# A change to a kernel

A Trainium2 kernel in raw Bass. Each change is traced through the code before it is run; then its result is given, and at the end why.

## The inputs

The reference program's inputs, by name, type and shape:

~~~text
x: float32 [4, 512, 256]
ctx_768: float32 [4, 64, 192]
L0_attn_Wq: float32 [256, 256]
L0_attn_Wk: float32 [256, 256]
L0_attn_Wv: float32 [256, 256]
L0_attn_Wo: float32 [256, 256]
L0_xattn_Wq: float32 [256, 1024]
L0_xattn_Wk: float32 [192, 1024]
L0_xattn_Wv: float32 [192, 1024]
L0_xattn_Wo: float32 [1024, 256]
L0_xattn_bo: float32 [256]
L0_ffn_router_w: float32 [8, 256]
L0_ffn_router_b: float32 [8]
L0_ffn_experts_inter: float32 [7, 256, 1024]
L0_ffn_experts_out: float32 [7, 1024, 256]
L1_attn_Wq: float32 [256, 256]
L1_attn_bq: float32 [256]
L1_attn_Wk: float32 [256, 256]
L1_attn_bk: float32 [256]
L1_attn_Wv: float32 [256, 256]
L1_attn_bv: float32 [256]
L1_attn_Wo: float32 [256, 256]
L1_attn_bo: float32 [256]
L1_xattn_Wq: float32 [256, 256]
L1_xattn_bq: float32 [256]
L1_xattn_Wkv: float32 [512, 192]
L1_xattn_bkv: float32 [512]
L1_xattn_Wo: float32 [256, 256]
L1_xattn_bo: float32 [256]
L1_ffn_wg: float32 [256, 8]
L1_ffn_w1: float32 [8, 256, 1024]
L1_ffn_b1: float32 [8, 1024]
L1_ffn_w2: float32 [8, 1024, 256]
L1_ffn_b2: float32 [8, 256]
L2_attn_W_in: float32 [1024, 256]
L2_attn_conv_w: float32 [512, 1, 4]
L2_attn_conv_b: float32 [512]
L2_attn_W_x: float32 [33, 512]
L2_attn_W_dt: float32 [512, 1]
L2_attn_b_dt: float32 [512]
L2_attn_A_log: float32 [16]
L2_attn_D_param: float32 [512]
L2_attn_W_out: float32 [256, 512]
L2_attn_ln_g: float32 [512]
L2_attn_ln_b: float32 [512]
L2_xattn_g_x: float32 [256]
L2_xattn_b_x: float32 [256]
L2_xattn_g_c: float32 [192]
L2_xattn_b_c: float32 [192]
L2_xattn_Wq: float32 [256, 1024]
L2_xattn_Wk: float32 [192, 1024]
L2_xattn_Wv: float32 [192, 1024]
L2_xattn_Wo: float32 [1024, 256]
L2_ffn_w_gate: float32 [768, 256]
L2_ffn_w_up: float32 [768, 256]
L2_ffn_w_down: float32 [256, 768]
L3_attn_A: float32 [64, 64]
L3_attn_B: float32 [64, 256]
L3_attn_C: float32 [256, 64]
L3_attn_gamma: float32 [256]
L3_attn_beta: float32 [256]
L3_xattn_Wq: float32 [256, 256]
L3_xattn_bq: float32 [256]
L3_xattn_Wk: float32 [192, 256]
L3_xattn_bk: float32 [256]
L3_xattn_Wv: float32 [192, 256]
L3_xattn_bv: float32 [256]
L3_xattn_Wo: float32 [256, 256]
L3_xattn_bo: float32 [256]
L3_ffn_w_gate: float32 [256, 8]
L3_ffn_w_expert: float32 [256, 256]
L3_ffn_b_expert: float32 [256]
~~~

## The kernel

This version passes the check below. Parts that the changes do not touch are left out, as marked.

~~~python
from contextlib import ExitStack
import concourse.bass as bass
from concourse import mybir
F32 = mybir.dt.float32
BF16 = mybir.dt.bfloat16
I32 = mybir.dt.int32
U32 = mybir.dt.uint32
ACT = mybir.ActivationFunctionType
ALU = mybir.AluOpType
AX = mybir.AxisListType.X
P = 128
BATCH, SEQ, DM = 4, 512, 256
TOK = BATCH * SEQ
TILES = TOK // P
QT = SEQ // P
KC = DM // P
HEADS = 16
BANK = 512
NBLK = TOK // BANK
LN_EPS = 1e-5
class Scope:
# ... lines 22 to 28 left out
    def __exit__(self, *a):
# ... lines 30 to 32 left out
        elif self.sems:
# ... lines 34 to 36 left out
    def sb(self, name, shape, dt=F32):
        return self.stack.enter_context(self.nc.sbuf_tensor(f"{self.prefix}_{name}", list(shape), dt))
    def ps(self, name, shape, dt=F32):
        return self.stack.enter_context(self.nc.psum_tensor(f"{self.prefix}_{name}", list(shape), dt))
    def sem(self, name):
        self.sems.append(self.nc.alloc_semaphore(f"{self.prefix}_{name}"))
        return self.sems[-1]
    def block(self):
        return self.nc.Block()
class Chain:
    def __init__(self, eng, sem, base=0):
        self.eng, self.sem, self.base, self.n = eng, sem, base, 0
    def step(self, ins):
        self.n += 1
        ins.then_inc(self.sem, 1)
        self.eng.wait_ge(self.sem, self.base + self.n)
def setup_constants(nc, S, c):
    c["ident"] = S.sb("ident", [P, P])
    c["ones"] = S.sb("ones", [P, P])
    made = S.sem("const_made")
    with S.block() as block:
        @block.gpsimd
        def _(pool):
            nc.gpsimd.memset(c["ident"][:], 0.0).then_inc(made, 1)
            nc.gpsimd.memset(c["ones"][:], 1.0).then_inc(made, 1)
            pool.wait_ge(made, 2)
            nc.gpsimd.affine_select(out=c["ident"][:], in_=c["ident"][:], compare_op=ALU.not_equal, fill=1.0,
                                    base=0, pattern=[[-1, P]], channel_multiplier=1).then_inc(made, 1)
            pool.wait_ge(made, 3)
# ... lines 66 to 74 left out
def issue_loads(nc, block, loads, loaded):
    @block.sync
    def _(sp):
        for dst, src in loads[0::2]:
            sp.dma_start(dst, src).then_inc(loaded[0], 16)
        if loads:
            sp.wait_ge(loaded[0], 16 * len(loads[0::2]))
    def from_act(act):
        for dst, src in loads[1::2]:
            act.dma_start(dst, src).then_inc(loaded[1], 16)
    return from_act
def turn_blocks(nc, pe, groups, pt, ident, loads, loaded, tr_ready, copied):
# ... lines 87 to 91 left out
    for g, group in enumerate(groups):
        if g >= WBANKS:
            n = len(copied)
            pe.wait_ge(copied[g % n], (g - WBANKS) // n + 1)
        for j, (dst, src) in enumerate(group):
            r, n = src.shape[0], src.shape[1]
            ins = nc.tensor.transpose(pt[0:n, g % WBANKS, j, 0:r], src, ident[0:r, 0:r])
        ins.then_inc(tr_ready, 1)
def copy_blocks(eng, copy, groups, pt, tr_ready, copied, first, stride):
    for g in range(first, len(groups), stride):
        eng.wait_ge(tr_ready, g + 1)
        for j, (dst, src) in enumerate(groups[g]):
# ... lines 104 to 109 stand in the diff
    groups = [jobs[j:j + 4] for j in range(0, len(jobs), 4)]
    if "norm" in c:
        normalise(nc, c, *c.pop("norm"), loads, groups)
        return
    with Scope(nc, name) as T:
        pt = T.ps("wt", [P, WBANKS, 4, P])
        loaded, tr_ready = [T.sem("loaded_sp"), T.sem("loaded_act")], T.sem("tr_ready")
        copied = [T.sem("act_copied"), T.sem("dve_copied")]
        with T.block() as block:
            from_act = issue_loads(nc, block, loads, loaded)
            @block.tensor
            def _(pe):
                turn_blocks(nc, pe, groups, pt, c["ident"], loads, loaded, tr_ready, copied)
            @block.scalar
            def _(act):
                from_act(act)
                copy_blocks(act, nc.scalar.copy, groups, pt, tr_ready, copied[0], 0, 2)
                if loads[1::2]:
                    act.wait_ge(loaded[1], 16 * len(loads[1::2]))
            @block.vector
            def _(dve):
                copy_blocks(dve, nc.vector.tensor_copy, groups, pt, tr_ready, copied[1], 1, 2)
def normalise(nc, c, name, affine, loads, groups):
    x, xn, xnT, ident = c["x"], c["xn"], c["xnT"], c["ident"]
    rounds = 1 if affine is None else 2
    with Scope(nc, name) as S:
# ... lines 136 to 141 left out
        var_ready, std_ready, step = S.sem("var_ready"), S.sem("std_ready"), S.sem("step")
# ... lines 143 to 146 left out
        with S.block() as block:
            from_act = issue_loads(nc, block, loads, loaded)
            def copy_turned(eng, copy, half):
                for g in range(half, TILES // 2, 2):
                    eng.wait_ge(tr_ready, g + 1)
                    for kc in range(KC):
                        ins = copy(xnT[:, kc, g * 2 * P:(g + 1) * 2 * P], pt[:, g % 4, 2 * kc:2 * kc + 2, :])
                    ins.then_inc(tr_copied[half], 1)
            @block.vector
            def _(dve):
                ch = Chain(dve, step)
                for r in range(rounds):
                    src = x if r == 0 else xn
# ... lines 160 to 173 left out
                if affine:
# ... lines 175 to 177 left out
                    nc.vector.tensor_tensor(xn[:], xn[:], gb[:, None, 1, :].to_broadcast([P, TILES, DM]), ALU.add).then_inc(xn_ready, TILES)
# ... lines 179 to 200 left out
HD = DM // HEADS
GH = 4
HP = 32
# ... lines 204 to 219 left out
def self_attention(nc, name, c, wts, given, window):
    x, xn, xnT = c["x"], c["xn"], c["xnT"]
# ... lines 222 to 228 left out
    W = SPAN if window else SEQ
# ... lines 230 to 235 left out
    with Scope(nc, name) as S:
# ... lines 237 to 239 left out
        wo = S.sb("wo", [P, KC, DM])
        bqk = S.sb("bqk", [P, 2 * KC]) if given else None
        bvb = S.sb("bvb", [P, DM]) if given else None
        bob = S.sb("bob", [P, DM]) if given else None
        with Scope(nc, name + "w") as R:
            loads, jobs = [], []
# ... lines 246 to 271 left out
        rden = S.sb("rden", [P, 2, QT, GH])
        o_n = S.sb("o_n", [P, 2, QT, DM])
        onT = S.sb("onT", [P, KC, SEQ])
        pT = xn[:].rearrange("p t n -> p (t n)").rearrange("p (u w) -> p u w", w=SEQ)
        s1, s2 = S.ps("s1", [P, 3, BANK]), S.ps("s2", [P, 2, BANK])
        o_ps = S.ps("o_ps", [P, BANK])
        m_ps = S.ps("m_ps", [P, 2, BANK])
        A, B = Bank(S, "bank_a"), Bank(S, "bank_b")
# ... lines 280 to 373 left out
                        ins = nc.tensor.transpose(m_ps[:, 1, q * P:(q + 1) * P], o_raw[:, s % 2, q * P:(q + 1) * P], c["ident"][:])
# ... lines 375 to 380 left out
                            ins = nc.tensor.transpose(m_ps[:, at, q * P:(q + 1) * P], o_n[:, b % 2, q, k * P:(k + 1) * P], c["ident"][:])
# ... lines 382 to 488 left out
                def add(b):
                    for half, (bank, at) in enumerate(((A, 0), (B, 1))):
                        dve.wait_ge(bank.ready, y_at[b, half])
                        tiles = x[:, b * QT + 2 * half:b * QT + 2 * half + 2, :]
                        V.tensor_tensor(tiles, tiles, m_ps[:, at, :].rearrange("p (t n) -> p t n", n=DM), ALU.add).then_inc(bank.free, 1)
                V.tensor_copy(identb[:], c["ident"][:]).then_inc(cleared, 1)
# ... lines 495 to 557 left out
                def copy_out(s):
                    act.wait_ge(pv_done, (s + 1) * QT)
                    if s >= 2:
                        act.wait_ge(B.ready, turn_at[s - 2])
                    E.copy(o_raw[:, s % 2, :], o_ps[:]).then_inc(o_copied, 1)
# ... lines 563 to 685 left out
CTX, CD = 64, 192
CTOK = BATCH * CTX
CT = CTOK // P
CK = ((0, P), (P, CD - P))
HK = HEADS * CTX
def cross_attention(nc, name, c, wts, dh, out_in=False, norm_ctx=False, clamp=None):
    x, xnT, ident, ones = c["x"], c["xnT"], c["ident"], c["ones"]
    inner = HEADS * dh
    NC = inner // P
    HC = P // dh
    bq, bo = wts.get("bq"), wts.get("bo")
    kv_biased = "bk" in wts or "bkv" in wts
    with Scope(nc, name) as S:
# ... lines 699 to 702 left out
        bob = S.sb("bob", [P, DM]) if bo is not None else None
        guarded = clamp is not None
        flag = S.sb("flag", [P, 1], I32) if guarded else None
        with Scope(nc, name + "p") as W:
            wqT = W.sb("wqT", [P, NC, DM])
            wo = W.sb("wo", [P, NC, DM])
            wkv = W.sb("wkv", [P, 2, 2, inner])
            ctxT = W.sb("ctxT", [P, 2, CTOK])
            kvT = W.sb("kvT", [P, 2, NC, CTOK])
            ctx = W.sb("ctx", [P, CT, CD])
            heads = W.sb("heads", [P, HC])
# ... lines 714 to 716 left out
            made = W.sem("made")
# ... lines 718 to 732 left out
                    rawo = R.sb("rawo", [P, KC, DM])
# ... lines 734 to 776 left out
                    step, var_ready, std_ready = R.sem("step"), R.sem("var_ready"), R.sem("std_ready")
# ... lines 778 to 793 left out
                        def _(act):
                            act.wait_ge(var_ready, 1)
                            nc.scalar.activation(tmp[:], tmp[:], ACT.Sqrt).then_inc(std_ready, 1)
# ... lines 797 to 822 left out
            with Scope(nc, name + "g") as R:
# ... lines 824 to 831 left out
                    sums, isnan = R.sb("sums", [P, 2 * BATCH + 1]), R.sb("isnan", [P, 2 * BATCH + 1])
# ... lines 833 to 842 left out
                with R.block() as block:
                    @block.gpsimd
                    def _(pool):
                        for b in range(BATCH):
                            if b >= 2:
                                pool.wait_ge(vo_ready, b - 1)
                            diagonal(nc.gpsimd, b, 1).then_inc(v_diag_ready, 1)
# ... lines 850 to 915 left out
                    def _(act):
                        for b in range(BATCH):
                            act.wait_ge(vo_ready, b + 1)
                            nc.scalar.copy(vo[:, b].rearrange("p j n -> p (j n)"), vo_ps[:].rearrange("p a b n -> p (a b n)")).then_inc(vo_copied, 1)
                            if guarded:
# ... lines 921 to 924 left out
                                nc.scalar.activation(junk[:], qk[:, b].rearrange("p k n -> p (k n)"), ACT.Identity,
                                                     accum_out=sums[:, b:b + 1]).then_inc(summed, 1)
                                act.wait_ge(summed, 2 * b + 1)
                                nc.scalar.activation(junk[0:1, 0:HK], brow[0:1, b, :], ACT.Identity,
                                                     accum_out=sums[0:1, BATCH + b:BATCH + b + 1]).then_inc(summed, 1)
        s_ps = S.ps("s_ps", [P, 2, HK])
        t_ps = S.ps("t_ps", [P, HK])
        y_ps = S.ps("y_ps", [P, BANK])
        x_now = S.sb("x_now", [P, QT, KC, P])
        shifted = S.sb("shifted", [P, 2, HEADS, CTX])
        probs = S.sb("probs", [P, 2, HEADS, CTX])
        probsT = S.sb("probsT", [P, 2, HK])
        negmax = S.sb("negmax", [P, 2, HEADS])
# ... lines 938 to 954 left out
        def run(eng, program, if_nan=False):
# ... lines 956 to 958 left out
            found = eng.value_load(flag[0:1, 0:1], min_val=0, max_val=1)
            with eng.If(found != 0 if if_nan else found == 0):
                program()
        with S.block() as block:
# ... lines 963 to 978 left out
            def _(pe):
                def program():
                    pe.sem_inc(pT_ready, 2)
                    def scores(b, q, t):
# ... lines 983 to 1011 left out
            def _(dve):
                def program():
                    dve.sem_inc(y_added, 1)
                    dve.sem_inc(shifted_ready, 2)
                    SHIFT_STEPS = 1 + (clamp is not None)
                    def shift(b, q, t):
                        ch = Chain(dve, shift_step, t * SHIFT_STEPS)
                        dve.wait_ge(scores_ready, t + 1)
                        src = s_ps[:, q % 2].rearrange("p (h k) -> p h k", k=CTX)
                        if clamp:
                            ch.step(nc.vector.tensor_scalar(clamped[:, q % 2], src, clamp, -clamp, ALU.min, ALU.max))
                            src = clamped[:, q % 2]
# ... lines 1024 to 1026 left out
                        nc.vector.tensor_tensor(shifted[:, q % 2], src, negmax[:, q % 2, :, None].to_broadcast([P, HEADS, CTX]),
                                                ALU.add).then_inc(shifted_ready, 1)
                    def finish(b, q, t):
                        dve.wait_ge(exp_ready, t + 1)
                        Chain(dve, finish_step, t).step(nc.vector.tensor_reduce(rsum[:, q % 2], shifted[:, q % 2], AX, ALU.add))
                        nc.vector.reciprocal(rsum[:, q % 2], rsum[:, q % 2]).then_inc(sum_ready, 1)
                    def body(b, q, t, left):
# ... lines 1034 to 1039 left out
                        dve.wait_ge(y_ready, t + 1)
                        nc.vector.tensor_tensor(x[:, t, :], x[:, t, :], y_ps[:, 0:DM], ALU.add).then_inc(y_added, 1)
# ... lines 1042 to 1047 left out
            def _(act):
                def program():
                    act.sem_inc(pT_copied, 1)
                    def exp(b, q, t):
                        act.wait_ge(shifted_ready, t + 3)
                        nc.scalar.activation(shifted[:, q % 2], shifted[:, q % 2], ACT.Exp).then_inc(exp_ready, 1)
                    def body(b, q, t, left):
                        act.wait_ge(pT_ready, t + 3)
                        nc.scalar.copy(probsT[:, q % 2], t_ps[:]).then_inc(pT_copied, 1)
# ... lines 1057 to 1061 left out
                run(act, program)
        if guarded:
            share = S.sb("share", [P, P])
            share_ready, mean_ready, mean_added, bias_added = (S.sem(n) for n in ("share_ready", "mean_ready", "mean_added", "bias_added"))
            with S.block() as block:
                @block.tensor
                def _(pe):
                    def program():
                        pe.wait_ge(share_ready, 1)
                        for b in range(BATCH):
                            if b:
                                pe.wait_ge(mean_added, b)
                            for j in range(HK // P):
                                ins = nc.tensor.matmul(y_ps[:, 0:DM], share[:], vo[:, b, j, :], start=j == 0, stop=j == HK // P - 1)
                            ins.then_inc(mean_ready, 1)
                    run(pe, program, True)
                @block.vector
                def _(dve):
                    def program():
                        nc.vector.memset(share[:], 1.0 / CTX).then_inc(share_ready, 1)
                        nc.vector.tensor_tensor(x[:], x[:], bob[:, None, :].to_broadcast([P, TILES, DM]), ALU.add).then_inc(bias_added, 1)
                        dve.wait_ge(bias_added, 1)
                        for b in range(BATCH):
# ... lines 1085 to 1090 stand in the diff
def route(nc, S, name, c, gate_w, gate_b, transposed, choices, capacity, dropped_expert=None):
    xnT, ident, ones = c["xnT"], c["ident"], c["ones"]
    T3 = [P, TILES, NE]
    res = {n: [S.sb(f"{n}{j}", [P, TILES]) for j in range(choices)] for n in ("weight", "keep", "slot")}
    with Scope(nc, name) as R:
        wg = R.sb("wg", [P, KC, NE])
        loads, jobs = [], []
        if transposed:
            raw = R.sb("raw", [NE, DM])
            loads.append((raw[:], gate_w))
            jobs = [(wg[:, k, :], raw[:, k * P:(k + 1) * P]) for k in range(KC)]
        else:
            loads.append((wg[:], gate_w.rearrange("(k p) e -> p k e", p=P)))
        bias = None
        if gate_b is not None:
            bias = R.sb("bias", [P, NE])
            loads.append((bias[:], gate_b[None, :].to_broadcast([P, NE])))
        prepare(nc, name + "t", c, loads, jobs)
        lg_ps = R.ps("lg_ps", [P, BANK])
        pos_ps = R.ps("pos_ps", [P, BANK])
        tot_ps = R.ps("tot_ps", [P, BANK])
# ... lines 1112 to 1116 left out
        before = R.sb("before", [P, P])
        lg_ready, shifted_ready, exp_ready, mask_ready, counts_ready, step, made = (R.sem(n) for n in (
# ... lines 1119 to 1123 left out
        with R.block() as block:
            @block.gpsimd
            def _(pool):
                nc.gpsimd.iota(number[:], pattern=[[1, NE]], base=0, channel_multiplier=0,
                               allow_small_or_imprecise_dtypes=True).then_inc(made, 1)
                nc.gpsimd.memset(before[:], 1.0).then_inc(made, 1)
                pool.wait_ge(made, 2)
                nc.gpsimd.affine_select(out=before[:], in_=before[:], compare_op=ALU.is_ge, fill=0.0, base=-1,
                                        pattern=[[1, P]], channel_multiplier=-1).then_inc(made, 1)
            @block.tensor
            def _(pe):
# ... lines 1135 to 1139 left out
                pe.wait_ge(made, 3)
# ... lines 1141 to 1143 left out
                nc.tensor.matmul(tot_ps[:, 0:TILES * NE], ones[:], flat, start=True, stop=True).then_inc(counts_ready, 1)
            @block.scalar
            def _(act):
                act.wait_ge(shifted_ready, 1)
                nc.scalar.activation(probs[:], logits[:], ACT.Exp).then_inc(exp_ready, 1)
            @block.vector
            def _(dve):
# ... lines 1151 to 1159 left out
                v.tensor_tensor(logits[:], logits[:], per_tile(small), ALU.subtract).then_inc(shifted_ready, 1)
                dve.wait_ge(exp_ready, 1)
# ... lines 1162 to 1188 left out
                src, dst = sums_a, sums_b
                for d in (1, 2, 4, 8):
                    ch.step(v.tensor_copy(dst[:, 0:d, :], src[:, 0:d, :]))
                    ch.step(v.tensor_tensor(dst[:, d:, :], src[:, d:, :], src[:, 0:TILES - d, :], ALU.add))
                    src, dst = dst, src
# ... lines 1194 to 1219 left out
def gated_linear(nc, name, c, wts, capacity):
    x, xnT = c["x"], c["xnT"]
    with Scope(nc, name) as S:
# ... lines 1223 to 1228 left out
        y_ready, y_read, step = S.sem("y_ready"), S.sem("y_read"), S.sem("step")
# ... lines 1230 to 1250 left out
def mixture(nc, name, c, wts, n_exp, choices, disp, eout, filled):
    x, xn, ident, ones = c["x"], c["xn"], c["ident"], c["ones"]
    cap = TOK // NE
    CTL = cap // P
    HID = 1024
    HC = HID // P
# ... lines 1257 to 1261 left out
        S.noop = S.sb("noop", [P, TILES]) if l0 else None
# ... lines 1263 to 1290 left out
        t_ps = S.ps("t_ps", [P, KC, cap])
# ... lines 1292 to 1442 left out
def quantised_ffn(nc, name, c, wts):
    x, xn, xnT, ident, ones = c["x"], c["xn"], c["xnT"], c["ident"], c["ones"]
    FF = 768
    FC = FF // P
# ... lines 1447 to 1459 left out
            step = R.sem("step")
# ... lines 1461 to 1493 left out
         y_ready, y_added) = (S.sem(n) for n in ("step", "peak_ready", "row_ps_ready", "row_ready", "all_ready", "x_quantised", "ff_ready",
                                                 "ff_copied", "rounded", "sig_ready", "o_ready", "y_ready", "y_added"))
# ... lines 1496 to 1613 left out
def state_space(nc, name, c, wts):
    x, xn, xnT, ident = c["x"], c["xn"], c["xnT"], c["ident"]
    NS = 64
    ROUNDS = 9
    with Scope(nc, name) as S:
# ... lines 1619 to 1626 left out
                def _(dve):
                    nc.vector.memset(bT[:], 0.0)
                    nc.vector.memset(pw[:], 0.0)
# ... lines 1630 to 1636 left out
        X = S.sb("X", [P, 2, SEQ])
# ... lines 1638 to 1640 left out
        u_ready, added, p_ready, p_copied, y_ready, y_free = (S.sem(n) for n in ("u_ready", "added", "p_ready", "p_copied", "y_ready", "y_free"))
# ... lines 1642 to 1686 left out
        base = S.sb("base", [P, TILES, DM])
        low = S.sb("low", [P, TILES, DM])
        finite = S.sb("finite", [P, TILES, DM], I32)
        step, var_ready, std_ready = S.sem("step"), S.sem("var_ready"), S.sem("std_ready")
# ... lines 1691 to 1713 left out
            def _(act):
                act.wait_ge(var_ready, 1)
                nc.scalar.activation(tmp[:], tmp[:], ACT.Sqrt).then_inc(std_ready, 1)
def selective_scan(nc, name, c, wts):
    x, xn, xnT, ident, ones = c["x"], c["xn"], c["xnT"], c["ident"], c["ones"]
# ... lines 1719 to 1721 left out
    with Scope(nc, name) as S:
# ... lines 1723 to 1727 left out
        A = S.sb("A", [P, NST])
        sel = S.sb("sel", [P, 2 * NST, P], BF16)
        hmax = S.sb("hmax", [P, BATCH * NST * 2 + 1])
        flag_f, flag = S.sb("flag_f", [P, 2]), S.sb("flag", [P, 1], I32)
        with Scope(nc, name + "w") as R:
            raw_in, raw_out, raw_x = R.sb("raw_in", [P, 8, DM]), R.sb("raw_out", [P, KC, DI]), R.sb("raw_x", [NX, DI])
            made, a_ready = R.sem("made"), R.sem("a_ready")
# ... lines 1735 to 1748 left out
                def _(pool):
                    ch = Chain(pool, made)
                    ch.step(nc.gpsimd.memset(sel[:], 0.0))
                    for n in range(3):
                        ch.step(nc.gpsimd.affine_select(out=sel[:], in_=sel[:], compare_op=ALU.not_equal, fill=1.0, base=-2 * NST * n,
                                                        pattern=[[-1, 2 * NST], [0, P]], channel_multiplier=1))
                @block.vector
                def _(dve):
                    nc.vector.memset(hmax[:], 0.0)
                    nc.vector.tensor_scalar(A[:], A[:], 5.0, None, ALU.min).then_inc(a_ready, 1)
                    dve.wait_ge(a_ready, 2)
                    nc.vector.tensor_scalar(A[:], A[:], -1.0, None, ALU.mult)
                @block.scalar
                def _(act):
                    act.wait_ge(a_ready, 1)
                    nc.scalar.activation(A[:], A[:], ACT.Exp).then_inc(a_ready, 1)
# ... lines 1765 to 1775 left out
            def _(dve):
                nc.vector.memset(T["xd3"][:], 0.0)
# ... lines 1778 to 1780 left out
            step, summed, bad = F.sem("step"), F.sem("summed"), F.sem("bad")
# ... lines 1782 to 1793 left out
                def _(pe):
                    pe.wait_ge(bad, 1)
                    nc.tensor.matmul(b_ps[:, 0, 0:1], ones[:], flag_f[:, 1:2], start=True, stop=True).then_inc(summed, 1)
# ... lines 1797 to 1800 left out
            def _(dve):
                nc.vector.tensor_tensor(x[:], x[:], xn[:], ALU.add)
def scan_pass(F, name, nc, c, T, ps, w, hmax, gate_dram, dims, flag):
    def run(eng, program):
        if flag is None:
            program()
            return
        with eng.If(eng.value_load(flag[0:1, 0:1], min_val=0, max_val=1) != 0):
            program()
    for part, block in (("i", scan_inputs), ("r", scan_states if flag is not None else scan_fast), ("o", scan_outputs if flag is not None else scan_close)):
# ... lines 1811 to 1813 left out
    xnT = c["xnT"]
# ... lines 1815 to 1853 left out
                nc.tensor.matmul(b_ps[:, 0, :], c["ones"][NX - 1:NX, :], xd[NX - 1:NX, :], start=True, stop=True).then_inc(dt_ps_ready, 1)
# ... lines 1855 to 1867 left out
            def program():
                pe.sem_inc(pre_ready, 1)
                batches(pe, first, both, last)
# ... lines 1871 to 1929 left out
            def program():
                step = Chain(dve, split_done)
                step.step(V.memset(xc, 0.0))
                batches(dve, first, both, last)
# ... lines 1934 to 1961 left out
            def program():
                act.sem_inc(z_stored, 16)
                batches(act, first, both, softplus_tail)
            run(act, program)
        @block.sync
        def _(sp):
            def program():
                with sp.Fori(0, BATCH) as b:
                    sp.wait_ge(z_done, b * C4 + C4)
                    sp.dma_start(gate_dram[bass.ds(b, 1)].rearrange("b p c t -> p (b c) t"), gate).then_inc(z_stored, 16)
                sp.wait_ge(z_stored, 16 * BATCH + 16)
            run(sp, program)
def scan_states(G, nc, c, T, ps, w, hmax, gate_dram, dims, exact, run):
    ident = c["ident"]
# ... lines 1976 to 2083 left out
    ident, xn = c["ident"], c["xn"]
    winT, wxT, woutT, cols, conv_w, A, sel = w
    acc, b_ps, t_ps = ps
# ... lines 2087 to 2182 left out
        def _(pool):
            for i in range(N):
                pool.wait_ge(w_ready, i + 1)
                nc.gpsimd.tensor_scalar(wd[:, i % 3], wd[:, i % 3], 10.0, -10.0, ALU.min, ALU.max).then_inc(clipped, 1)
                pool.wait_ge(dA_made, i + 1)
                nc.gpsimd.memset(dA[:, i % 2, :, 0:1], 0.0).then_inc(dA_ready, 1)
# ... lines 2189 to 2196 left out
            def weigh(i, tb):
                b, n, r = i // NST, i % NST, turn_use(i, tb)
                act.wait_ge(t_ready, r + 1)
                if i:
                    act.wait_ge(acc_done, QT * (i - 1) + tb + 1)
                E.activation(hCT[:, tb, :], t_ps[:, r % 2, :], ACT.Copy, scale=ct[:, b % 2, tb, n:n + 1]).then_inc(hC_ready, 1)
# ... lines 2203 to 2207 left out
            def copy_out(b):
                act.wait_ge(acc_done, QT * NST * (b + 1))
                act.wait_ge(dtu_ready, b + 1)
                E.copy(dt_all[:, b], acc[:]).then_inc(y_copied, 1)
# ... lines 2212 to 2230 left out
    xn, ident = c["xn"], c["ident"]
    winT, wxT, woutT, cols, conv_w, A, sel = w
    yT, d_ps, _ = ps
# ... lines 2234 to 2239 left out
    step, var_ready, std_ready, stats_ready, skip_ready, normed, yT_ready, mixed, gated, delta_ready, delta_copied, gate_even = (G.sem(n) for n in (
        "step", "var_ready", "std_ready", "stats_ready", "skip_ready", "normed", "yT_ready", "mixed", "gated", "delta_ready", "delta_copied", "gate_even"))
# ... lines 2242 to 2305 left out
            def copy_out(b):
                for half in range(2):
                    act.wait_ge(delta_ready, 2 * b + half + 1)
                    t = b * QT + 2 * half
                    E.copy(xn[:, t:t + 2, :], d_ps[:, half, :].rearrange("p (t n) -> p t n", n=DM)).then_inc(delta_copied, 1)
# ... lines 2311 to 2323 left out
        def _(sp):
            for b in range(BATCH):
                if b >= 2:
                    sp.wait_ge(gated, b - 1)
                sp.dma_start(gate[:, b % 2], gate_dram[b]).then_inc((gate_even, gate_odd)[b % 2], 16)
def scan_outputs(G, nc, c, T, ps, w, hmax, gate_dram, dims, exact, run):
    xn, ones = c["xn"], c["ones"]
# ... lines 2331 to 2349 left out
    with G.block() as block:
# ... lines 2351 to 2380 left out
            def program():
                pe.sem_inc(centred, 1)
                batches(pe, first, both, project)
# ... lines 2384 to 2419 left out
            def program():
                dve.sem_inc(v_ready, 1)
                dve.sem_inc(delta_ready, 1)
                batches(dve, first, both, finish)
            run(dve, program)
        @block.scalar
        def _(act):
            E = nc.scalar
# ... lines 2428 to 2436 left out
            def copy_out(b):
                for q in range(QT):
                    act.wait_ge(delta_ready, b * QT + (q + 2))
                    E.copy(xn[:, b * QT + q, :], big[:, q, 0:DM]).then_inc(delta_copied, 1)
# ... lines 2441 to 2447 left out
            def program():
                act.sem_inc(delta_copied, 4)
                batches(act, first, both, copy_out)
            run(act, program)
        @block.sync
        def _(sp):
            def program():
                sp.dma_start(gate[:, 0], gate_dram[0]).then_inc(gate_in, 16)
                with sp.Fori(1, BATCH) as b:
                    sp.wait_ge(yf_ready, b)
                    sp.dma_start(gate[:, 0], gate_dram[bass.ds(b, 1)].rearrange("b p c t -> p (b c) t")).then_inc(gate_in, 16)
            run(sp, program)
EXP_M20 = 2.0611536224385579e-09
EXP_70 = 2.2e30
def zero_fill_slots(nc, S, c):
# ... lines 2463 to 2469 left out
    with S.block() as block:
        @block.vector
        def _(dve):
            nc.vector.memset(zeros[:], 0.0).then_inc(zeroed, 1)
        @block.scalar
        def _(act):
            act.wait_ge(zeroed, 1)
            for n in range(2):
                disp, _, filled = c[f"moe{n}"]
                act.dma_start(disp.rearrange("(t p) d -> p t d", p=P),
                              zeros[:, None, :].to_broadcast([P, disp.shape[0] // P, DM])).then_inc(filled, 16)
def decoder_kernel(nc, w, out, first=0, last=12):
    c = {}
    def of(prefix):
        return {n[len(prefix):]: ap for n, ap in w.items() if n.startswith(prefix)}
    def stage(n):
        return first <= n < last
    with Scope(nc, "g") as S:
        c["x"] = S.sb("x", [P, TILES, DM])
        c["xn"] = S.sb("xn", [P, TILES, DM])
        c["xnT"] = S.sb("xnT", [P, KC, TOK])
# ... lines 2491 to 2494 left out
        c["ctx_dram"] = w["ctx_768"].rearrange("b k c -> (b k) c").rearrange("(t p) c -> p t c", p=P)
# ... lines 2496 to 2498 left out
            def _(sp):
                for q in range(4):
                    sp.dma_start(c["x"][:, 4 * q:4 * q + 4, :], x_dram[:, 4 * q:4 * q + 4, :]).then_inc(x_loaded, 16)
                sp.wait_ge(x_loaded, 64)
        if stage(0):
            c["norm"] = ("l0a", None)
            self_attention(nc, "l0at", c, of("L0_attn_"), given=False, window=True)
        if stage(1):
            c["norm"] = ("l0b", None)
            cross_attention(nc, "l0x", c, of("L0_xattn_"), dh=64)
        if stage(2):
            c["norm"] = ("l0c", None)
            mixture(nc, "l0f", c, of("L0_ffn_"), 7, 2, *c["moe0"])
        if stage(3):
            c["norm"] = ("l1a", None)
# ... lines 2514 to 2520 stand in the diff
        if stage(6):
            c["norm"] = ("l2a", None)
            selective_scan(nc, "l2s", c, of("L2_attn_"))
        if stage(7):
            l2x = of("L2_xattn_")
            c["norm"] = ("l2b", (l2x["g_x"], l2x["b_x"]))
            cross_attention(nc, "l2x", c, l2x, dh=64, norm_ctx=True)
        if stage(8):
            c["norm"] = ("l2c", None)
            quantised_ffn(nc, "l2f", c, of("L2_ffn_"))
        if stage(9):
            c["norm"] = ("l3a", None)
# ... lines 2533 to 2539 stand in the diff
        with S.block() as block:
            @block.sync
            def _(sp):
                for q in range(4):
                    sp.dma_start(out_dram[:, 4 * q:4 * q + 4, :], c["x"][:, 4 * q:4 * q + 4, :]).then_inc(x_stored, 16)
                sp.wait_ge(x_stored, 64)
                for n in range(2):
                    sp.wait_ge(c[f"moe{n}"][2], 16)
_OUTS = [((4, 512, 256), "float32")]
def kernel(**inputs):
    import numpy as _np
# ... lines 2551 to 2555 left out
    for name, value in inputs.items():
        a = _np.ascontiguousarray(value)
        arrays[f"in_{name}_dram"] = a
        args[name] = nc.dram_tensor(f"in_{name}_dram", a.shape, _mybir.dt.from_np(a.dtype), kind="ExternalInput").ap()
    shape, dtype = _OUTS[0]
    out = nc.dram_tensor("out_0_dram", shape, _mybir.dt.from_np(_np.dtype(dtype)), kind="ExternalOutput").ap()
# ... lines 2562 to 2564 left out
~~~

## The check

Each version is built for the chip and then run in the instruction-level simulator with its race detector on. The run must end, and the outputs must be finite and agree with the reference within bounds. A version can fail by a data race, a semaphore race, a deadlock, NaN or inf, wrong values, a read of memory that it has not written, or a refusal by the build. The simulator fills memory that was never written with NaN and refuses most reads of bytes that still belong to an earlier tile.

## Change 1, to the kernel above

~~~diff
--- before.py
+++ after.py
@@ -104,6 +104,8 @@
             ps = pt[0:src.shape[1], g % WBANKS, j, 0:src.shape[0]]
             if len(dst.shape) == 3:
                 ps = ps.rearrange("p (a b) -> p a b", b=dst.shape[2])
+            elif len(dst.shape) == 4:
+                ps = ps.rearrange("p (a b c) -> p a b c", b=dst.shape[2], c=dst.shape[3])
             ins = copy(dst, ps)
         ins.then_inc(copied, 1)
 def prepare(nc, name, c, loads, jobs):
@@ -1085,6 +1087,318 @@
                             dve.wait_ge(mean_ready, b + 1)
                             tiles_b = x[:, b * QT:(b + 1) * QT, :]
                             nc.vector.tensor_tensor(tiles_b, tiles_b, y_ps[:, None, 0:DM].to_broadcast([P, QT, DM]), ALU.add).then_inc(mean_added, 1)
+                    run(dve, program, True)
+def narrow_cross_attention(nc, name, c, wts, out_in=False, clamp=None):
+    x, xnT, ident, ones = c["x"], c["xnT"], c["ident"], c["ones"]
+    D = DM // HEADS
+    HC = P // D
+    NT = TILES
+    V1 = D + 1
+    guarded = clamp is not None
+    bk_row = wts["bkv"].rearrange("(h n w) -> n h w", n=2, w=D)[0:1] if out_in else wts["bk"].rearrange("(o h w) -> o h w", o=1, w=D)
+    bv_row = wts["bkv"].rearrange("(h n w) -> n h w", n=2, w=D)[1:2] if out_in else wts["bv"].rearrange("(o h w) -> o h w", o=1, w=D)
+    with Scope(nc, name) as S:
+        wq, wo = S.sb("wq", [P, KC, DM]), S.sb("wo", [P, KC, DM])
+        wkv = S.sb("wkv", [P, 2, 2, DM])
+        bq, bk = S.sb("bq", [P, KC]), S.sb("bk", [1, HEADS, D])
+        bv, bob = S.sb("bv", [P, HEADS, D]), S.sb("bob", [P, DM])
+        ctxT = S.sb("ctxT", [P, 2, CTOK])
+        flag = S.sb("flag", [P, 1], I32) if guarded else None
+        with Scope(nc, name + "r") as R:
+            ctx = R.sb("ctx", [P, CT, CD])
+            loads, jobs = [(ctx[:], c["ctx_dram"])], []
+            if out_in:
+                rawkv, rawq, rawo = R.sb("rawkv", [P, 4, CD]), R.sb("rawq", [P, KC, DM]), R.sb("rawo", [P, KC, DM])
+                loads += [(rawkv[:], wts["Wkv"].rearrange("(i p) c -> p i c", p=P)), (rawq[:], wts["Wq"].rearrange("(c p) d -> p c d", p=P)),
+                          (rawo[:], wts["Wo"].rearrange("(c p) d -> p c d", p=P))]
+                for i in range(4):
+                    for k, (k0, kn) in enumerate(CK):
+                        jobs.append((wkv[0:kn, k, :, i * 4 * D:(i + 1) * 4 * D].rearrange("p n (h w) -> p h n w", w=D), rawkv[:, i, k0:k0 + kn]))
+                for dst, src in ((wq, rawq), (wo, rawo)):
+                    for k in range(KC):
+                        for o in range(KC):
+                            jobs.append((dst[:, k, o * P:(o + 1) * P], src[:, o, k * P:(k + 1) * P]))
+            else:
+                loads += [(wq[:], wts["Wq"].rearrange("(k p) n -> p k n", p=P)), (wo[:], wts["Wo"].rearrange("(k p) n -> p k n", p=P))]
+                for n, w in enumerate(("Wk", "Wv")):
+                    for k, (k0, kn) in enumerate(CK):
+                        loads.append((wkv[0:kn, k, n, :], wts[w][k0:k0 + kn, :]))
+            loads += [(bq[:], wts["bq"].rearrange("(c p) -> p c", p=P)), (bk[:], bk_row), (bv[:], bv_row.to_broadcast([P, HEADS, D])),
+                      (bob[:], wts["bo"][None, :].to_broadcast([P, DM]))]
+            jobs += [(ctxT[0:kn, k, i * P:(i + 1) * P], ctx[:, i, k0:k0 + kn]) for i in range(CT) for k, (k0, kn) in enumerate(CK)]
+            with nc.allow_non_contiguous_dma(reason="bias vectors by feature"):
+                prepare(nc, name + "t", c, loads, jobs)
+        heads = S.sb("heads", [P, HC])
+        ctxd = S.sb("ctxd", [P, 2, BATCH, 2, CTX])
+        kT = S.sb("kT", [P, KC, CTOK])
+        kd = S.sb("kd", [P, BATCH, KC, HC, CTX])
+        vd = S.sb("vd", [P, BATCH, HEADS, V1])
+        qT = S.sb("qT", [P, KC, TOK])
+        s_ps, t_ps = S.ps("s_ps", [P, 2, HK]), S.ps("t_ps", [P, HK])
+        o_ps, m_ps = S.ps("o_ps", [P, BANK]), S.ps("m_ps", [P, BANK])
+        with Scope(nc, name + "k") as R:
+            (made, k_ready, k_copied, dup_made, v_ready, v_kept, q_ready, q_kept, bo_added, diag_made, cleared, nan_step, nan_found, nan_ready) = (R.sem(n) for n in (
+                "made", "k_ready", "k_copied", "dup_made", "v_ready", "v_kept", "q_ready", "q_kept", "bo_added", "diag_made", "cleared", "nan_step", "nan_found", "nan_ready"))
+            sums, isnan, anynan = (R.sb(n, [P, BATCH * KC + 1]) for n in ("sums", "isnan", "anynan")) if guarded else (None, None, None)
+            ones_row = R.sb("ones_row", [1, CTOK])
+            q_bank = s_ps[:].rearrange("p a (b n) -> p (a b) n", n=BANK)
+            with R.block() as block:
+                @block.gpsimd
+                def _(pool):
+                    G = nc.gpsimd
+                    ch = Chain(pool, made)
+                    ch.step(G.memset(ones_row[:], 1.0))
+                    ch.step(G.memset(heads[:], 1.0))
+                    ch.step(G.affine_select(out=heads[:], in_=heads[:], compare_op=ALU.is_ge, fill=0.0, base=0, pattern=[[-D, HC]], channel_multiplier=1))
+                    ch.step(G.affine_select(out=heads[:], in_=heads[:], compare_op=ALU.is_ge, fill=0.0, base=D - 1, pattern=[[D, HC]], channel_multiplier=-1))
+                    G.tensor_tensor(x[:], x[:], bob[:, None, :].to_broadcast([P, TILES, DM]), ALU.add).then_inc(bo_added, 1)
+                @block.tensor
+                def _(pe):
+                    for o in range(KC):
+                        for k, (k0, kn) in enumerate(CK):
+                            nc.tensor.matmul(m_ps[:, o * CTOK:(o + 1) * CTOK], wkv[0:kn, k, 0, o * P:(o + 1) * P], ctxT[0:kn, k, :], start=k == 0, stop=False)
+                        if o == 0:
+                            pe.wait_ge(made, 1)
+                        nc.tensor.matmul(m_ps[:, o * CTOK:(o + 1) * CTOK], bk[0:1, o * HC:(o + 1) * HC, :].rearrange("o h w -> o (h w)"), ones_row[0:1, :],
+                                         start=False, stop=True).then_inc(k_ready, 1)
+                    for b in range(BATCH):
+                        if b == 1:
+                            pe.wait_ge(dup_made, 2)
+                            for v in range(BATCH):
+                                for k, (k0, kn) in enumerate(CK):
+                                    ins = nc.tensor.matmul(t_ps[:, v * DM:(v + 1) * DM], ctxd[0:kn, k, v].rearrange("p r k -> p (r k)"), wkv[0:kn, k, 1, :],
+                                                           start=k == 0, stop=k == 1)
+                                ins.then_inc(v_ready, 1)
+                        for o in range(KC):
+                            j = b * KC + o
+                            if j >= 4:
+                                pe.wait_ge(q_kept, j - 3)
+                            for k in range(KC):
+                                ins = nc.tensor.matmul(q_bank[:, j % 4, :], wq[:, k, o * P:(o + 1) * P], xnT[:, k, b * SEQ:(b + 1) * SEQ],
+                                                       start=k == 0, stop=k == KC - 1)
+                            ins.then_inc(q_ready, 1)
+                    if guarded:
+                        pe.wait_ge(nan_found, 1)
+                        pe.wait_ge(k_copied, KC)
+                        nc.tensor.matmul(m_ps[:, 0:1], ones[:], anynan[:, 0:1], start=True, stop=True).then_inc(nan_ready, 1)
+                @block.scalar
+                def _(act):
+                    for j in range(BATCH * KC):
+                        b, o = j // KC, j % KC
+                        act.wait_ge(q_ready, j + 1)
+                        if guarded:
+                            if j == 0:
+                                act.wait_ge(cleared, 1)
+                            nc.scalar.activation(qT[:, o, b * SEQ:(b + 1) * SEQ], q_bank[:, j % 4, :], ACT.Identity, bias=bq[:, o:o + 1],
+                                                 accum_out=sums[:, j:j + 1]).then_inc(q_kept, 1)
+                        else:
+                            nc.scalar.activation(qT[:, o, b * SEQ:(b + 1) * SEQ], q_bank[:, j % 4, :], ACT.Identity, bias=bq[:, o:o + 1]).then_inc(q_kept, 1)
+                @block.vector
+                def _(dve):
+                    V = nc.vector
+                    if guarded:
+                        V.memset(sums[:], 0.0).then_inc(cleared, 1)
+                    for k, (k0, kn) in enumerate(CK):
+                        V.tensor_copy(ctxd[0:kn, k], ctxT[0:kn, k].rearrange("p (b k) -> p b k", k=CTX)[:, :, None, :].to_broadcast([kn, BATCH, 2, CTX])).then_inc(dup_made, 1)
+                    V.memset(vd[:], 0.0).then_inc(diag_made, 1)
+                    for o in range(KC):
+                        dve.wait_ge(k_ready, o + 1)
+                        V.tensor_scalar(kT[:, o, :], m_ps[:, o * CTOK:(o + 1) * CTOK], D ** -0.5, None, ALU.mult).then_inc(k_copied, 1)
+                    dve.wait_ge(made, 4)
+                    dve.wait_ge(k_copied, KC)
+                    for b in range(BATCH):
+                        for o in range(KC):
+                            V.tensor_tensor(kd[:, b, o], kT[:, o, None, b * CTX:(b + 1) * CTX].to_broadcast([P, HC, CTX]),
+                                            heads[:, :, None].to_broadcast([P, HC, CTX]), ALU.mult)
+                    dve.wait_ge(diag_made, 1)
+                    for r in range(2):
+                        at = slice(r * CTX, (r + 1) * CTX)
+                        V.memset(vd[at, :, r::2, D:V1], 1.0)
+                        for b in range(BATCH):
+                            dve.wait_ge(v_ready, b + 1)
+                            V.tensor_tensor(vd[at, b, r::2, 0:D], t_ps[at, b * DM:(b + 1) * DM].rearrange("p (h w) -> p h w", w=D)[:, r::2, :],
+                                            bv[at, r::2, :], ALU.add).then_inc(v_kept, 1)
+                    if guarded:
+                        ch = Chain(dve, nan_step)
+                        dve.wait_ge(cleared, 1)
+                        ch.step(V.tensor_reduce(sums[:, BATCH * KC:], kT[:].rearrange("p k n -> p (k n)"), AX, ALU.add))
+                        dve.wait_ge(q_kept, BATCH * KC)
+                        ch.step(V.tensor_tensor(isnan[:], sums[:], sums[:], ALU.not_equal))
+                        V.tensor_reduce(anynan[:, 0:1], isnan[:], AX, ALU.max).then_inc(nan_found, 1)
+                        dve.wait_ge(nan_ready, 1)
+                        V.tensor_scalar(flag[:], m_ps[:, 0:1], 0.5, None, ALU.is_gt)
+        shifted = S.sb("shifted", [P, 3, HEADS, CTX])
+        pT = S.sb("pT", [P, 2, HK])
+        negmax, rden = S.sb("negmax", [P, 2, HEADS]), S.sb("rden", [P, 2, HEADS])
+        o_n, oT = S.sb("o_n", [P, 2, HEADS, D]), S.sb("oT", [P, 2, KC, P])
+        (scores_ready, shift_step, shifted_ready, exp_ready, turned, pT_copied, o_ready, div_step, on_ready, oT_ready, oT_copied, y_ready, y_added) = (S.sem(n) for n in (
+            "scores_ready", "shift_step", "shifted_ready", "exp_ready", "turned", "pT_copied", "o_ready", "div_step", "on_ready", "oT_ready", "oT_copied", "y_ready", "y_added"))
+        def run(eng, program, if_nan=False):
+            if not guarded:
+                program()
+                return
+            found = eng.value_load(flag[0:1, 0:1], min_val=0, max_val=1)
+            with eng.If(found != 0 if if_nan else found == 0):
+                program()
+        with S.block() as block:
+            @block.tensor
+            def _(pe):
+                def scores(t):
+                    if t >= 2:
+                        pe.wait_ge(shifted_ready, t - 1)
+                    for k in range(KC):
+                        ins = nc.tensor.matmul(s_ps[:, t % 2, k * BANK:(k + 1) * BANK], qT[:, k, t * P:(t + 1) * P],
+                                               kd[:, t // QT, k].rearrange("p h k -> p (h k)"), start=True, stop=True)
+                    ins.then_inc(scores_ready, 1)
+                def turn(t):
+                    pe.wait_ge(exp_ready, t + 1)
+                    if t:
+                        pe.wait_ge(pT_copied, t)
+                    for j in range(HK // P):
+                        ins = nc.tensor.transpose(t_ps[:, j * P:(j + 1) * P], shifted[:, t % 3, 2 * j:2 * j + 2, :].rearrange("p h k -> p (h k)"), ident[:])
+                    ins.then_inc(turned, 1)
+                def weigh(t):
+                    pe.wait_ge(pT_copied, t + 1)
+                    if t:
+                        pe.wait_ge(on_ready, t)
+                    for j in range(HK // P):
+                        ins = nc.tensor.matmul(o_ps[:, j * 2 * V1:(j + 1) * 2 * V1], pT[:, t % 2, j * P:(j + 1) * P],
+                                               vd[:, t // QT, 2 * j:2 * j + 2, :].rearrange("p h w -> p (h w)"), start=True, stop=True)
+                    ins.then_inc(o_ready, 1)
+                def turn_out(t):
+                    pe.wait_ge(on_ready, t + 1)
+                    if t:
+                        pe.wait_ge(oT_copied, t)
+                    for k in range(KC):
+                        ins = nc.tensor.transpose(m_ps[:, k * P:(k + 1) * P], o_n[:, t % 2, k * HC:(k + 1) * HC, :].rearrange("p h w -> p (h w)"), ident[:])
+                    ins.then_inc(oT_ready, 1)
+                def outputs(t):
+                    pe.wait_ge(oT_copied, t + 1)
+                    if t:
+                        pe.wait_ge(y_added, t)
+                    for k in range(KC):
+                        ins = nc.tensor.matmul(m_ps[:, DM:2 * DM], oT[:, t % 2, k, :], wo[:, k, :], start=k == 0, stop=k == KC - 1)
+                    ins.then_inc(y_ready, 1)
+                def program():
+                    scores(0)
+                    scores(1)
+                    turn(0)
+                    for t in range(NT):
+                        if t + 2 < NT:
+                            scores(t + 2)
+                        if t:
+                            turn_out(t - 1)
+                        if t + 1 < NT:
+                            turn(t + 1)
+                        weigh(t)
+                        if t:
+                            outputs(t - 1)
+                    turn_out(NT - 1)
+                    outputs(NT - 1)
+                run(pe, program)
+            @block.vector
+            def _(dve):
+                V = nc.vector
+                def shift(t):
+                    ch = Chain(dve, shift_step, t * (3 if clamp else 1))
+                    dve.wait_ge(scores_ready, t + 1)
+                    src = s_ps[:, t % 2].rearrange("p (h k) -> p h k", k=CTX)
+                    top = negmax[:, t % 2]
+                    low = top[:, :, None].to_broadcast([P, HEADS, CTX])
+                    ch.step(V.tensor_reduce(top, src, AX, ALU.max, negate=True))
+                    if t >= 3:
+                        dve.wait_ge(turned, t - 2)
+                    if clamp:
+                        ch.step(V.tensor_scalar(top, top, clamp, -clamp, ALU.min, ALU.max))
+                        ch.step(V.scalar_tensor_tensor(out=shifted[:, t % 3], in0=src, scalar=-clamp, in1=low, op0=ALU.max, op1=ALU.add))
+                        V.tensor_scalar(shifted[:, t % 3], shifted[:, t % 3], 0.0, None, ALU.min).then_inc(shifted_ready, 1)
+                    else:
+                        V.tensor_tensor(shifted[:, t % 3], src, low, ALU.add).then_inc(shifted_ready, 1)
+                def divide(t):
+                    dve.wait_ge(o_ready, t + 1)
+                    src = o_ps[:, 0:HEADS * V1].rearrange("p (h w) -> p h w", w=V1)
+                    Chain(dve, div_step, t).step(V.reciprocal(rden[:, t % 2], src[:, :, D]))
+                    if t >= 2:
+                        dve.wait_ge(oT_ready, t - 1)
+                    V.tensor_tensor(o_n[:, t % 2], src[:, :, 0:D], rden[:, t % 2, :, None].to_broadcast([P, HEADS, D]), ALU.mult).then_inc(on_ready, 1)
+                def add(t):
+                    dve.wait_ge(y_ready, t + 1)
+                    V.tensor_tensor(x[:, t, :], x[:, t, :], m_ps[:, DM:2 * DM], ALU.add).then_inc(y_added, 1)
+                def program():
+                    shift(0)
+                    shift(1)
+                    for t in range(NT):
+                        if t + 2 < NT:
+                            shift(t + 2)
+                        divide(t)
+                        if t:
+                            add(t - 1)
+                    add(NT - 1)
+                run(dve, program)
+            @block.scalar
+            def _(act):
+                E = nc.scalar
+                def exp(t):
+                    act.wait_ge(shifted_ready, t + 1)
+                    E.activation(shifted[:, t % 3], shifted[:, t % 3], ACT.Exp).then_inc(exp_ready, 1)
+                def copy_turned(t):
+                    act.wait_ge(turned, t + 1)
+                    if t >= 2:
+                        act.wait_ge(o_ready, t - 1)
+                    E.copy(pT[:, t % 2, :], t_ps[:]).then_inc(pT_copied, 1)
+                def copy_out(t):
+                    act.wait_ge(oT_ready, t + 1)
+                    if t >= 2:
+                        act.wait_ge(y_ready, t - 1)
+                    E.copy(oT[:, t % 2].rearrange("p k t -> p (k t)"), m_ps[:, 0:DM]).then_inc(oT_copied, 1)
+                def program():
+                    exp(0)
+                    exp(1)
+                    copy_turned(0)
+                    for t in range(NT):
+                        if t:
+                            copy_out(t - 1)
+                        if t + 1 < NT:
+                            copy_turned(t + 1)
+                        if t + 2 < NT:
+                            exp(t + 2)
+                    copy_out(NT - 1)
+                run(act, program)
+        if guarded:
+            share, vm = S.sb("share", [P, P]), S.sb("vm", [P, BATCH, HEADS, D])
+            share_ready, mean_ready, mean_copied, out_ready, out_added = (S.sem(n) for n in (
+                "share_ready", "mean_ready", "mean_copied", "out_ready", "out_added"))
+            with S.block() as block:
+                @block.tensor
+                def _(pe):
+                    def program():
+                        pe.wait_ge(share_ready, 2)
+                        for b in range(BATCH):
+                            for k in range(KC):
+                                ins = nc.tensor.matmul(m_ps[:, k * P:(k + 1) * P], vm[:, b, k * HC:(k + 1) * HC, :].rearrange("p h w -> p (h w)"), share[:],
+                                                       start=True, stop=True)
+                            ins.then_inc(mean_ready, 1)
+                            pe.wait_ge(mean_copied, b + 1)
+                            if b:
+                                pe.wait_ge(out_added, b)
+                            for k in range(KC):
+                                ins = nc.tensor.matmul(m_ps[:, DM:2 * DM], oT[:, 0, k, :], wo[:, k, :], start=k == 0, stop=k == KC - 1)
+                            ins.then_inc(out_ready, 1)
+                    run(pe, program, True)
+                @block.vector
+                def _(dve):
+                    def program():
+                        V = nc.vector
+                        V.memset(share[:], 1.0 / CTX).then_inc(share_ready, 1)
+                        V.tensor_copy(vm[:], vd[:, :, :, 0:D]).then_inc(share_ready, 1)
+                        for b in range(BATCH):
+                            dve.wait_ge(mean_ready, b + 1)
+                            if b:
+                                dve.wait_ge(out_ready, b)
+                            V.tensor_copy(oT[:, 0].rearrange("p k t -> p (k t)"), m_ps[:, 0:DM]).then_inc(mean_copied, 1)
+                            dve.wait_ge(out_ready, b + 1)
+                            tiles_b = x[:, b * QT:(b + 1) * QT, :]
+                            V.tensor_tensor(tiles_b, tiles_b, m_ps[:, None, DM:2 * DM].to_broadcast([P, QT, DM]), ALU.add).then_inc(out_added, 1)
                     run(dve, program, True)
 NE = 8
 BIG = 1 << 20
@@ -2514,7 +2828,7 @@
             self_attention(nc, "l1at", c, of("L1_attn_"), given=True, window=False)
         if stage(4):
             c["norm"] = ("l1b", None)
-            cross_attention(nc, "l1x", c, of("L1_xattn_"), dh=16, out_in=True)
+            narrow_cross_attention(nc, "l1x", c, of("L1_xattn_"), out_in=True)
         if stage(5):
             c["norm"] = ("l1c", None)
             mixture(nc, "l1f", c, of("L1_ffn_"), 8, 1, *c["moe1"])
@@ -2533,7 +2847,7 @@
             state_space(nc, "l3s", c, of("L3_attn_"))
         if stage(10):
             c["norm"] = ("l3b", None)
-            cross_attention(nc, "l3x", c, of("L3_xattn_"), dh=16, clamp=1e4)
+            narrow_cross_attention(nc, "l3x", c, of("L3_xattn_"), clamp=1e4)
         if stage(11):
             c["norm"] = ("l3c", None)
             gated_linear(nc, "l3f", c, of("L3_ffn_"), 100)
~~~

### Trace

1. Hunks in order.
- `copy_blocks`: a 4-D `dst` gets a 4-D view of `pt`.
- New `narrow_cross_attention`: weight loads and transposes through `prepare`; a "k" block that builds `kT`, `kd`, `vd`, `qT` and `flag`; a main block pipelined over 16 tiles; a guarded NaN block. PSUM tensors are `s_ps`, `t_ps`, `o_ps` and `m_ps`.
- Stages 4 (`out_in=True`, unguarded) and 10 (`clamp=1e4`, guarded) call the new function.

2. Sizes. D=16, HC=8, V1=17, CTOK=256, HK=1024.
- `s_ps` [P,2,1024] fp32 takes 4 banks, `t_ps` 2, `o_ps` 1, `m_ps` 1, for 8 of 8 banks. They are allocated after `prepare` returns, so its `pt` is already freed.
- SBUF per partition: `x`, `xn`, `xnT` 48 KiB, `qT` 16, `kd` 8, `shifted` 12, `pT` 8, the rest about 30. This is far below 208 KiB.

3. 4-D copy. `dst` is `wkv[0:kn,k,:,i*64:(i+1)*64]` viewed as [kn,4,2,16]. The source `rawkv[:, i, k0:k0+kn]` is [128,kn], so `ps` is [kn,128], split with b=2, c=16, a=4. Row i·128+p of `Wkv` is read as (h,n,w), matching `bkv`'s `(h n w)`. Each i covers 4 heads, which is 64 columns per n. The shapes agree, and all `wkv` rows read as `0:kn` are written.

4. K projection, TensorE, in the "k" block. `m_ps` is [P,512] fp32, one 2 KiB bank.
- o=0 writes `m_ps[:, 0:256]` with two matmuls, then `pe.wait_ge(made, 1)`, then the bias matmul with `.then_inc(k_ready, 1)`, so `k_ready`=1.
- o=1 goes straight on to `m_ps[:, 256:512]`. The only wait in the loop is under `if o == 0`, so three more matmuls write the same bank with no wait in front of them.
- Written-bits: o=1's `start=True` clears the bank's bits after o=0's group has ended, and the data stays. The accumulation is sound.

5. K evacuation, VectorE. For o=0: `dve.wait_ge(k_ready, 1)`, then `V.tensor_scalar(kT[:, 0, :], m_ps[:, 0:256], ...)`. Does anything keep this read apart from TensorE's o=1 writes?
- The read is released by the last o=0 matmul, and the o=1 matmuls are issued directly behind it.
- TensorE waits on `k_copied` only at the end, under `if guarded`, which comes after o=1.
- VectorE waits for `k_ready` 2 only on the next trip, after the o=0 read.
- The columns are disjoint, but both accesses cover all 128 partitions of one bank. The Trainium skill, "PSUM — Partial Sum Buffer", states that two engines on one bank and quadrant collide even at different addresses, and that PSUM is to be guarded by bank and quadrant.
- The read and the writes are unordered. This is a bank conflict, present in both stage 4 and stage 10.

6. V projection into `t_ps` (2 banks). v=0,1 go to bank 0 and v=2,3 to bank 1.
- VectorE waits `v_ready` b+1 and reads `t_ps[at, b*256:(b+1)*256]`.
- At b=0 it needs only `v_ready` 1, while TensorE writes v=1 into bank 0 with no wait. At b=2 the same happens in bank 1 against v=3.
- This is a second unordered pair of the same kind.
- `ctxd` is covered by `pe.wait_ge(dup_made, 2)`.

7. Q projection. `q_bank` has four separate banks.
- j=0..3 fill banks 0..3. j=4 waits `q_kept` 1, which is ScalarE's read of bank 0. j=7 waits 4 for bank 3.
- ScalarE waits `q_ready` j+1, so each bank is held by one engine at a time.
- `sums` is cleared before j=0 through `cleared`. This part closes.

8. Same-engine order on VectorE.
- `kT` → `kd` is covered by `dve.wait_ge(k_copied, KC)`, and `heads` by `made` 4.
- The `vd` zero memset comes before the ones and values through `diag_made` 1.
- The ones land at column D and the values at 0:D, which are disjoint.
- `flag`, `kd` and `vd` reach the next block across the block boundary. The `Scope.__exit__` lines are left out.
- On GpSimd, the `x += bob` instruction touches only `x` and `bob`, which no other engine uses in this block.

9. Values. `heads[p,h]` is 1 for 16h ≤ p ≤ 16h+15.
- A scores matmul writes 512 columns (8 heads × 64 keys) into one bank.
- Transpose j puts head 2j on partitions 0–63 and head 2j+1 on 64–127, matching `vd[at,:,r::2]`.
- `ctxd` repeats the 64 keys on both halves, so both halves of `t_ps` hold V.
- `weigh` writes 8×34=272 ≤ 512 columns of `o_ps`, with the denominator in column 16 of each head.
- The clamp form, min(max(s,−c)+clamp(−max),0), equals clamp(s)−max(clamp(s)), including the case s>c.
- No value fault shows.

10. Main block, single-engine banks.
- `scores(2)` waits `shifted_ready` 1, so `shift(0)` has finished with `s_ps[:,0]`.
- `turn(t)` waits `pT_copied` t.
- `weigh(t)` waits `on_ready` t.
- `shift(3)` waits `turned` 1 for slot 0.
- At t=15, `weigh(15)` waits `on_ready` 15, from `divide(14)`. These are ordered.

11. Main block, `m_ps`. The halves `0:DM` and `DM:2*DM` share the bank.
- TensorE order: t=1 runs `turn_out(0)`, `turn(2)`, `weigh(1)`, `outputs(0)`. t=2 runs `scores(4)`, `turn_out(1)`.
- `turn_out(1)` waits `on_ready` 2 and `oT_copied` 1. VectorE's order is `divide(1)` (`on_ready` 2) and then `add(0)`, which reads `m_ps[:, 256:512]`.
- `turn_out(1)` has no wait on `y_added`, so its transposes into `0:256` are unordered with `add(0)`.
- `copy_out(1)` on ScalarE waits `oT_ready` 2 only, so it is also unordered with `add(0)`.
- The pattern repeats on every tile up to `turn_out(15)` against `add(14)`. This is a third bank conflict.

12. Deadlock check.
- TensorE t=0: `scores(2)` needs `shift(0)`; `turn(1)` needs `exp(1)` and `copy_turned(0)`, both in ScalarE's prologue; `weigh(0)` is then free.
- t=1: `turn_out(0)` needs `divide(0)`, which follows `shift(2)` and `weigh(0)`.
- `turn(2)` needs `exp(2)`, which ScalarE issues at t=0 after `copy_turned(1)`.
- `outputs(0)` needs `copy_out(0)`, which follows `turn_out(0)`.
- t=8 has the same offsets, and the tail reaches `y_added` 16. No cycle appears.

13. Guarded block: at b=1 the mean matmuls write `m_ps[:, 0:256]` with no wait on `out_added` 1, against VectorE's read of `256:512`. This block runs only when `flag` is set.

14. Operands. Both `bk` and `ones_row` start at partition 0. Each VectorE instruction has at most one PSUM input. PSUM writes are fp32, and GpSimd touches none of PSUM. `bv[at]` is the only SBUF input of its instruction. How the builder treats the zero-step and strided 4-D views, the Trainium skill does not say.

15. Weighing. Space fits, the counts close and the values trace correctly. The first fault met is step 5, in stage 4: VectorE's read of `m_ps[:, 0:256]` after `k_ready` 1 against TensorE's o=1 matmuls in the same bank, with nothing ordering them on any schedule. Steps 6 and 11 follow with the same class of fault, and step 11 recurs on every tile. The forecast is a data race in the form of a PSUM bank conflict.

Verdict before the run: it fails with a data race (chance of passing: 10 in 100).

### Result

The version failed with a data race.

~~~text
PsumBankConflict: PSUM bank conflict (core 0): DVE READ(l1x_m_ps) and the earlier PE WRITE(l1x_m_ps) both use PSUM bank 7, partitions 0-31, and nothing orders them: the earlier instruction is PE instruction #3260 and engine DVE is only synchronized with PE instructions through #3259.
Prior Instruction I-10013 :  PE Matmult out=[dt.float32@l1x_m_ps_set+256:[[512, 128], [1, 256]]] in=[dt.float32@l1x_ctxT_set:[[512, 128], [1, 256]], dt.float32@l1x_wkv_set+128:[[1024, 128], [1, 128]]] start_tensor_calc=True stop_tensor_calc=False tile_size=(128, 128) tile_position=(0, 0) 
Current Instruction I-10069 : DVE TensorScalarPtr wait:S[l1xk_k_ready]>=1 out=[dt.float32@l1x_kT_set:[[512, 128], [1, 256]]] in=[dt.float32@l1x_m_ps_set:[[512, 128], [1, 256]], 0.25] op0=AluOpType.mult reverse0=False op1=AluOpType.bypass reverse1=False apply_transpose=False is_tensor_scalar_addr=False is_scalar_tensor_tensor=False is_tensor_tensor_scan=False negate_second_output=False  update:S[l1xk_k_copied]++1
~~~

## Trying a fix

Step 5 found it: `V.tensor_scalar` (I-10069) reads `m_ps[:, 0:256]` at `k_ready` 1, synchronised through PE #3259, while the o=1 matmul #3260 (I-10013) writes `m_ps+256` in bank 7. Steps 6, 11 and 13 name the same slip elsewhere, mended too.

~~~diff
--- before.py
+++ after.py
@@ -1203,5 +1203,5 @@
                     V.memset(vd[:], 0.0).then_inc(diag_made, 1)
                     for o in range(KC):
-                        dve.wait_ge(k_ready, o + 1)
+                        dve.wait_ge(k_ready, KC)
                         V.tensor_scalar(kT[:, o, :], m_ps[:, o * CTOK:(o + 1) * CTOK], D ** -0.5, None, ALU.mult).then_inc(k_copied, 1)
                     dve.wait_ge(made, 4)
@@ -1216,5 +1216,5 @@
                         V.memset(vd[at, :, r::2, D:V1], 1.0)
                         for b in range(BATCH):
-                            dve.wait_ge(v_ready, b + 1)
+                            dve.wait_ge(v_ready, b // 2 * 2 + 2)
                             V.tensor_tensor(vd[at, b, r::2, 0:D], t_ps[at, b * DM:(b + 1) * DM].rearrange("p (h w) -> p h w", w=D)[:, r::2, :],
                                             bv[at, r::2, :], ALU.add).then_inc(v_kept, 1)
@@ -1270,4 +1270,5 @@
                     if t:
                         pe.wait_ge(oT_copied, t)
+                        pe.wait_ge(y_added, t)
                     for k in range(KC):
                         ins = nc.tensor.transpose(m_ps[:, k * P:(k + 1) * P], o_n[:, t % 2, k * HC:(k + 1) * HC, :].rearrange("p h w -> p (h w)"), ident[:])
@@ -1375,4 +1376,6 @@
                         pe.wait_ge(share_ready, 2)
                         for b in range(BATCH):
+                            if b:
+                                pe.wait_ge(out_added, b)
                             for k in range(KC):
                                 ins = nc.tensor.matmul(m_ps[:, k * P:(k + 1) * P], vm[:, b, k * HC:(k + 1) * HC, :].rearrange("p h w -> p (h w)"), share[:],
@@ -1380,6 +1383,4 @@
                             ins.then_inc(mean_ready, 1)
                             pe.wait_ge(mean_copied, b + 1)
-                            if b:
-                                pe.wait_ge(out_added, b)
                             for k in range(KC):
                                 ins = nc.tensor.matmul(m_ps[:, DM:2 * DM], oT[:, 0, k, :], wo[:, k, :], start=k == 0, stop=k == KC - 1)
~~~

VectorE now reads K and V only after TensorE has finished the bank. `turn_out(t)` waits for `add(t - 1)`, which also orders `copy_out(t)`; that add needs `outputs(t - 1)`, issued earlier, so no cycle forms. The guarded block closes likewise. No count or space changes. The remaining risk is a fault hidden behind the first one, in values, the guarded path or left-out lines. Chance of passing: 84 in 100.

The patched version passed the check.

The run confirms that the patched version builds, runs and passes with the race detector on; it was not run on a chip. The patch is a cure: it orders the accesses that share a bank. It gives up the overlap of the o=0 copy with the o=1 matmuls, and of `add(t - 1)` with `turn_out(t)`. No hunk was tested alone, and nothing printed shows that the NaN branch ran.

## Why change 1 failed

The deciding rule is in the Trainium skill, "PSUM — Partial Sum Buffer": two engines on one bank and quadrant collide even at disjoint columns. Before the change, stages 4 and 10 ran `cross_attention`, whose printed output lines use only `y_ps[:, 0:DM]` of its own `y_ps`; these column-sharing lines did not exist.

On a chip, an overlap raises `PSUM_COLLISION` and the reader mostly gets wrong data, so `kT` would be harmed.

The trace in hindsight. Step 5 decided it, naming the exact pair in the message. Step 2 miscounts `kd`: 4×2×8×64 fp32 values take 16 KiB per partition, not 8, and the total still fits. Step 11 leaves `scores(3)` out of TensorE's order at t=1, which does not change its finding. The run settles that the build accepts the zero-step and strided 4-D views left open in step 14. Step 2 rested on the left-out `Scope.__exit__` lines for `pt` being freed; the build found space. The further conflicts of steps 6, 11 and 13 were not reported, as the first run stopped earlier; the patched version changes the waits at all three places. Their separate failure: not run.

To carry over. Where a change packs several results into column ranges of one PSUM tensor, map each range to its 2 KiB bank and check that any two accesses by different engines to the same bank and quadrant are ordered, by a wait on one side or the other, even where their columns are disjoint.
